# A change to a kernel

A Trainium2 kernel in raw Bass. Each change is traced through the code before it is run; then its result is given, and at the end why.

## The inputs

From the reference program:

~~~python
kernel_name = 'mk_macaron_d4_jaxref_r8_4f9ed2'
~~~

The reference program's inputs, by name, type and shape:

~~~text
L0_attn_x: float32 [4, 256, 256]
L0_attn_w_qkv: float32 [256, 768]
L0_attn_w_out: float32 [256, 256]
L0_attn_ln_scale: float32 [16]
L0_attn_ln_bias: float32 [16]
L0_ffn_lut: float32 [16]
L0_ffn_gate_idx: int32 [688, 256]
L0_ffn_up_idx: int32 [688, 256]
L0_ffn_down_idx: int32 [256, 688]
L1_attn_freqs: float32 [256, 32, 2]
L1_attn_wq_w: float32 [2048, 256]
L1_attn_wq_b: float32 [2048]
L1_attn_wkv_a_w: float32 [64, 256]
L1_attn_wkv_b_w: float32 [4096, 64]
L1_attn_norm_w: float32 [64]
L1_attn_out_w: float32 [256, 2048]
L1_attn_out_b: float32 [256]
L1_ffn_W_router: float32 [256, 8]
L1_ffn_We_gate: float32 [8, 256, 176]
L1_ffn_We_up: float32 [8, 256, 176]
L1_ffn_We_down: float32 [8, 176, 256]
L1_ffn_Ws_gate: float32 [256, 352]
L1_ffn_Ws_up: float32 [256, 352]
L1_ffn_Ws_down: float32 [352, 256]
L2_attn_Wq: float32 [256, 2048]
L2_attn_Wk: float32 [256, 2048]
L2_attn_Wv: float32 [256, 2048]
L2_attn_Wa: float32 [256, 16]
L2_attn_ba: float32 [16]
L2_attn_Wb: float32 [256, 16]
L2_attn_bb: float32 [16]
L2_attn_Wg: float32 [256, 2048]
L2_attn_Wo: float32 [2048, 256]
L2_attn_qcw: float32 [2048, 4]
L2_attn_qcb: float32 [2048]
L2_attn_kcw: float32 [2048, 4]
L2_attn_kcb: float32 [2048]
L2_attn_vcw: float32 [2048, 4]
L2_attn_vcb: float32 [2048]
L2_attn_ln_w: float32 [128]
L2_attn_ln_b: float32 [128]
L2_ffn_gate_w: float32 [64, 256]
L2_ffn_gate_up_proj: float32 [64, 256, 192]
L2_ffn_down_proj: float32 [64, 96, 256]
L2_ffn_shared_gate_w: float32 [192, 256]
L2_ffn_shared_up_w: float32 [192, 256]
L2_ffn_shared_down_w: float32 [256, 192]
L3_attn_wq: float32 [256, 256]
L3_attn_wk: float32 [256, 64]
L3_attn_wv: float32 [256, 64]
L3_attn_wo: float32 [256, 256]
L3_attn_wiq: float32 [256, 16]
L3_attn_wik: float32 [256, 16]
L3_attn_cwa: float32 [16]
L3_attn_cwb: float32 [16]
L3_ffn_w_up_q: int32 [1024, 256]
L3_ffn_w_up_scale: float32 [1024, 4]
L3_ffn_b_up: float32 [1024]
L3_ffn_w_up_lora_a: float32 [256, 16]
L3_ffn_w_up_lora_b: float32 [16, 1024]
L3_ffn_w_down_q: int32 [256, 1024]
L3_ffn_w_down_scale: float32 [256, 16]
L3_ffn_b_down: float32 [256]
L3_ffn_w_down_lora_a: float32 [1024, 16]
L3_ffn_w_down_lora_b: float32 [16, 256]
~~~

## The kernel

This version passes the check below. Parts that the changes do not touch are left out, as marked.

~~~python
import math
from contextlib import ExitStack
import concourse.bass as bass
from concourse import mybir
ALU = mybir.AluOpType
ACT = mybir.ActivationFunctionType
F32 = mybir.dt.float32
I32 = mybir.dt.int32
BF16 = mybir.dt.bfloat16
AX_X = mybir.AxisListType.X
AX_XY = mybir.AxisListType.XY
P = 128
BATCH, SEQ, D = 4, 256, 256
TOKENS = BATCH * SEQ
TILES = TOKENS // P
KC = D // P
HALF = 512
HALVES = TOKENS // HALF
# ... lines 19 to 24 left out
class Stage:
    def __init__(self, nc, name):
        self.nc, self.name, self.ctx, self.sems = nc, name, ExitStack(), []
        self.seen = nc.next_id()
    def __enter__(self):
        return self
    def sb(self, name, shape, dt=F32):
        return self.ctx.enter_context(self.nc.sbuf_tensor(f"{self.name}_{name}_{self.seen}", shape, dt))
    def ps(self, name, shape, dt=F32):
        return self.ctx.enter_context(self.nc.psum_tensor(f"{self.name}_{name}_{self.seen}", shape, dt))
    def sem(self, name):
        s = self.nc.alloc_semaphore(f"{self.name}_{name}_{self.seen}")
        self.sems.append(s)
        return s
    def block(self):
        self.blocks = ExitStack()
        return self.blocks.enter_context(self.nc.Block())
    def __exit__(self, *failed):
        if failed[0] is None:
            self.blocks.close()
            self.nc.clear_and_free_semaphores(self.sems)
            self.nc.all_engine_barrier()
            self.ctx.close()
class Core:
    def __init__(self, nc, ctx):
        def sb(name, shape, dt=F32):
            return ctx.enter_context(nc.sbuf_tensor(name, shape, dt))
# ... lines 52 to 56 left out
        self.before = sb("before", [P, P])
        self.upto = sb("upto", [P, P])
        self.after = sb("after", [P, P])
# ... lines 60 to 81 left out
        loaded = st.sem("loaded")
        filled = st.sem("filled")
        shaped = st.sem("shaped")
        block = st.block()
        @block.sync
        def _(sp):
            sp.dma_start(core.x[:], x_in.rearrange("(t p) d -> p t d", p=P)).then_inc(loaded, 16)
            sp.wait_ge(loaded, 16)
# ... lines 90 to 113 left out
        block = st.block()
        @block.sync
        def _(sp):
            sp.dma_start(out.rearrange("(t p) d -> p t d", p=P), core.x[:]).then_inc(stored, 16)
            sp.wait_ge(stored, 16)
def norm_stage(nc, core, kept=None, prefetch=None):
# ... lines 120 to 133 left out
        block = st.block()
        if prefetch is not None:
            @block.sync
            def _(sp):
                prefetch(sp)
# ... lines 139 to 155 left out
        def _(act):
            act.wait_ge(mean_var_done, TILES)
            act.activation(sd[:], mean_var[:, :, 1], ACT.Sqrt, bias=core.norm_eps[:]).then_inc(sd_done, 1)
            for h in range(HALVES):
                act.wait_ge(turned, KC * per_half * (h + 1))
                act.copy(core.xnT[:, 0, h * HALF:(h + 1) * HALF], turn[:, 0, h, :])
        @block.tensor
        def _(pe):
            for i in range(WARM):
                pe.matmul(turn[:, i % KC, (i // KC) % HALVES, :], core.ident[:], core.zeros[:, 0:HALF],
                          start=True, stop=True)
            for t in range(TILES):
                pe.wait_ge(xn_ready, t + 1)
                for c in range(KC):
                    pe.transpose(turn[:, c, t // per_half, (t % per_half) * P:(t % per_half + 1) * P],
                                 xn[:, t, c * P:(c + 1) * P], core.ident[:]).then_inc(turned, 1)
LUT = 16
# ... lines 173 to 178 left out
        gate = [st.sb(f"gate{h}", [F0, HALF]) for h in range(HALVES)]
# ... lines 180 to 182 left out
        ps_up = [st.ps(f"ps_up{h}", [P, HALF]) for h in range(HALVES)]
        ps_down = [[st.ps(f"ps_down{c}{h}", [P, HALF]) for h in range(HALVES)] for c in range(KC)]
        turn_banks = (ps_gate[0], ps_up[0], ps_gate[1], ps_up[1])
        up_done = st.sem("up_done")
        silu_done = st.sem("silu_done")
        hidden_ready = st.sem("hidden_ready")
        down_done = st.sem("down_done")
        sums_ready = [st.sem(f"sums_ready{c}") for c in range(KC)]
        turned = st.sem("turned")
        block = st.block()
# ... lines 193 to 258 left out
def l0_decode_ffn_stage(nc, core, name, w, lut, in_idx, out_idx, idle=None):
    N = IN0 + D
    OPERANDS = ((0, 1), (2,), (3, 4), (5,), (6, 7), (8,), (9, 10), (11,), (12, 13), (14, 15))
    PARTS = (range(0, 4), range(4, 7), range(7, 10))
# ... lines 263 to 265 left out
        gate = st.sb("gate", [F0, HALF])
        hidden = [st.sb(f"hidden{b}", [F0, TOKENS]) for b in range(2)]
        sums = st.sb("sums", [P, KC, TOKENS])
        table = st.sb("table", [P, LUT])
# ... lines 270 to 273 left out
        ps_up = st.ps("ps_up", [P, HALF])
        ps_w = [st.ps(f"ps_w{i}", [P, HALF]) for i in range(2)]
        ps_down = [[st.ps(f"ps_down{c}{h}", [P, HALF]) for h in range(HALVES)] for c in range(KC)]
# ... lines 277 to 285 left out
        up_done = st.sem("up_done")
        silu_done = st.sem("silu_done")
        hidden_ready = st.sem("hidden_ready")
        down_done = st.sem("down_done")
        sums_ready = [st.sem(f"sums_ready{c}") for c in range(KC)]
        turned = st.sem("turned")
        block = st.block()
        @block.sync
        def _(sp):
            sp.dma_start(table[:], lut.partition_broadcast(P)).then_inc(table_loaded, 16)
            sp.wait_ge(zeroed, 1)
            for u in range(UNITS0):
                sp.dma_start(idx[:, u, 0:IN0], in_idx[u]).then_inc(idx_loaded[u], 16)
                sp.dma_start(idx[0:F0, u, IN0:N], out_idx[u]).then_inc(idx_loaded[u], 16)
            if idle is not None:
                idle(sp)
        @block.gpsimd
        def _(pool):
            pool.memset(idx[64:P, :, IN0:N], 0).then_inc(zeroed, 1)
# ... lines 305 to 430 left out
HEAD = 16
# ... lines 432 to 443 left out
        loaded = st.sem("loaded")
        projected = st.sem("projected")
# ... lines 446 to 450 left out
        block = st.block()
# ... lines 452 to 456 left out
        def _(sp):
            sp.dma_start(w[:], weights.rearrange("(c p) n -> p c n", p=P)).then_inc(loaded, 16)
            sp.dma_start(angle[:], angles).then_inc(loaded, 16)
# ... lines 460 to 483 left out
        def _(pool):
            pool.wait_ge(loaded, 32)
            for t in range(TILES):
                pool.wait_ge(raw_ready, t + 1)
                if t >= 2:
                    pool.wait_ge(turned, 2 * (t - 1))
                pool.tensor_tensor(by_sin[t % 2][:].rearrange("p (n j) -> p n j", j=HALF_HEAD),
                                   raw[t % 2][:].rearrange("p (n j) -> p n j", j=HALF_HEAD),
                                   factor(t, 1), ALU.mult).then_inc(sin_ready, 1)
# ... lines 493 to 513 left out
def turn_stage(nc, core, name, src, chunks, dst, affine=None):
    with Stage(nc, name) as st:
        columns = st.sb("columns", [P, 2])
        loaded = st.sem("loaded")
        banks = [st.ps(f"bank{b}", [P, 4, P]) for b in range(4)]
        turned = st.sem("turned")
        copied = [st.sem(f"copied{e}") for e in range(2)]
        block = st.block()
        if affine is not None:
            @block.sync
            def _(sp):
                sp.dma_start(columns[:], affine).then_inc(loaded, 16)
        @block.tensor
        def _(pe):
            for t in range(TILES):
                if t >= 4:
                    pe.wait_ge(copied[t % 2], (t - 4) // 2 + 1)
                for c in range(chunks):
                    tr = pe.transpose(banks[t % 4][:, c, :], src[:, t, c * P:(c + 1) * P], core.ident[:])
                tr.then_inc(turned, 1)
# ... lines 534 to 560 left out
        banks = [st.ps(f"bank{q}", [P, 2, D]) for q in range(4)]
        loaded = st.sem("loaded")
        projected = st.sem("projected")
        block = st.block()
        @block.sync
        def _(sp):
            sp.dma_start(w[:], weights.rearrange("(c p) n -> p c n", p=P)).then_inc(loaded, 16)
        @block.tensor
        def _(pe):
            pe.wait_ge(loaded, 16)
            for t in range(TILES):
                for c in range(KC):
                    mm = pe.matmul(banks[t // 2][:, t % 2, :], oT[:, c, t * P:(t + 1) * P], w[:, c, :],
                                   start=(c == 0), stop=(c == KC - 1))
                mm.then_inc(projected, 1)
        @block.vector
        def _(dve):
            for q in range(4):
                dve.wait_ge(projected, 2 * q + 2)
                dve.tensor_tensor(core.x[:, 2 * q:2 * q + 2, :], core.x[:, 2 * q:2 * q + 2, :],
                                  banks[q][:], ALU.add)
def l0_head_norm_stage(nc, core, qk):
    PER = 2
    STEPS = TILES // PER
    ROWS = PER * 2 * HEADS
# ... lines 586 to 598 left out
        scaled = st.sem("scaled")
        block = st.block()
# ... lines 601 to 625 left out
        def _(act):
            for s in range(STEPS):
                act.wait_ge(centred, s + 1)
                if s >= 2:
                    act.wait_ge(spread_ready, s - 1)
                act.activation(squares[s % 2][:], heads(s), ACT.Square).then_inc(squared, 1)
                act.wait_ge(spread_ready, s + 1)
                act.activation(sd[s][:], spread[s][:], ACT.Sqrt, bias=core.norm_eps[:],
                               scale=1.0 / HEAD).then_inc(sd_ready, 1)
def l0_attention(nc, core, weights, angles, head_rows, affine, w_out):
    WIDE = 32
    GROUP = P // HEAD
    ROWS = P // WIDE
    with ExitStack() as ctx:
        def sb(name, shape):
            return ctx.enter_context(nc.sbuf_tensor(f"l0a_{name}", shape, F32))
        v1 = sb("v1", [P, TILES, HEADS, WIDE])
        qkT = sb("qkT", [P, 2 * KC, TOKENS])
        with nc.sbuf_tensor("l0a_qk", [P, TILES, 2 * D], F32) as qk:
# ... lines 645 to 649 left out
        with Stage(nc, "l0_heads") as st:
            own = st.sb("own", [P, GROUP])
            own_k = [st.sb(f"own_k{i}", [P, ROWS, TOKENS]) for i in range(2)]
            NB = 3
# ... lines 654 to 673 left out
            PAIRS = BATCH * HEADS // 2
# ... lines 675 to 679 left out
            def _(sp):
                sp.dma_start(own[:], head_rows).then_inc(own_loaded, 16)
# ... lines 682 to 789 left out
        oT = sb("oT", [P, KC, TOKENS])
# ... lines 791 to 793 left out
    def __init__(self, nc, ctx, name, t, layer, experts, units, f):
        def sb(tensor, shape):
            return ctx.enter_context(nc.sbuf_tensor(f"{name}_{tensor}", shape, F32))
        self.t, self.layer = t, layer
        self.router = sb("router", [P, KC, experts])
        self.shared_in = sb("shared_in", [P, units, KC, 2, f])
        self.shared_out = sb("shared_out", [f, units, D])
        self.router_loaded = nc.alloc_semaphore(f"{name}_router_loaded")
        self.shared_loaded = nc.alloc_semaphore(f"{name}_shared_loaded")
    def load(self, sp):
        t, layer = self.t, self.layer
        sp.dma_start(self.router[:], t[f"{layer}_router"].rearrange("(c p) n -> p c n", p=P)).then_inc(self.router_loaded, 16)
        sp.dma_start(self.shared_in[:], t[f"{layer}_shared_in_w"]).then_inc(self.shared_loaded, 16)
        sp.dma_start(self.shared_out[:], t[f"{layer}_shared_out_w"]).then_inc(self.shared_loaded, 16)
# ... lines 808 to 814 left out
def l1_experts_stage(nc, core, name, t, xn, rows, results, held, idle):
    E = EXPERTS1
# ... lines 817 to 822 left out
    with Stage(nc, name) as st:
# ... lines 824 to 831 left out
        spare = st.sb("spare", [P, 1])
        nth = st.sb("nth", [P, TILES, E])
# ... lines 834 to 851 left out
        w_out = st.sb("w_out", [PART1, E, 2, D])
# ... lines 853 to 858 left out
        gate = [st.sb(f"gate{b}", [P, EXPERT1]) for b in range(2)]
# ... lines 860 to 868 left out
        ranks = bank_h[:, 0:TILES * E]
# ... lines 870 to 906 left out
        block = st.block()
# ... lines 908 to 1072 left out
        def _(dve):
# ... lines 1074 to 1152 left out
            def take_x(i):
# ... lines 1154 to 1158 left out
                if i % CHUNK == 0:
                    chunk = chunks[i // CHUNK]
                    at = slice(chunk.start, chunk.stop)
# ... lines 1162 to 1186 left out
LATENT = 64
# ... lines 1188 to 1191 left out
class L1Weights:
    def __init__(self, nc, ctx):
        def sb(name, shape):
            return ctx.enter_context(nc.sbuf_tensor(f"l1w_{name}", shape, F32))
# ... lines 1196 to 1205 left out
    def load(self, sp, t):
        sp.dma_start(self.wa[:], t["l1_wkv_a"].rearrange("(c p) n -> p c n", p=P)).then_inc(self.small_loaded, 16)
        sp.dma_start(self.gain[:], t["l1_norm_w"].partition_broadcast(P)).then_inc(self.small_loaded, 16)
        sp.dma_start(self.columns[:], t["l1_columns"]).then_inc(self.small_loaded, 16)
        sp.dma_start(self.wk[:], t["l1_wk"]).then_inc(self.small_loaded, 16)
        sp.dma_start(self.wq[:], t["l1_wq"]).then_inc(self.wq_loaded, 16)
        sp.dma_start(self.wv[:], t["l1_wv"]).then_inc(self.wo_loaded, 16)
        sp.dma_start(self.wo[:], t["l1_wo"]).then_inc(self.wo_loaded, 16)
def l1_latent_stage(nc, core, wt, lat, latT, q_fold, q_bias, o_fold):
    SCALE = 1.0 / float(DH1) ** 0.5
    with Stage(nc, "latent") as st:
# ... lines 1217 to 1224 left out
        ps = st.ps("ps", [P, TILES, LATENT])
# ... lines 1226 to 1229 left out
        projected = st.sem("projected")
# ... lines 1231 to 1243 left out
        block = st.block()
# ... lines 1245 to 1261 left out
        def _(pe):
# ... lines 1263 to 1267 left out
            mm.then_inc(projected, 1)
            pe.wait_ge(wk_ready, 1)
            pe.wait_ge(wt.wq_loaded, 16)
            for g in range(4):
                for i in range(2):
                    p = 2 * g + i
                    for c in range(KC):
                        for e in range(2):
                            h = 2 * p + e
                            at = (i * KC + c) * P + e * LATENT
# ... lines 1278 to 1300 left out
        def _(act):
            act.wait_ge(projected, 1)
# ... lines 1303 to 1305 left out
            act.activation(rms[:], total[:], ACT.Sqrt, bias=eps[:], scale=1.0 / LATENT).then_inc(rms_ready, 1)
# ... lines 1307 to 1312 left out
            for e in range(2):
                rows = slice(e * LATENT, (e + 1) * LATENT)
                act.copy(latT[rows, e, HALF:], turn[rows, 1, :])
# ... lines 1316 to 1319 left out
        def _(dve):
# ... lines 1321 to 1325 left out
            dve.tensor_tensor(plain[:], ps[:], inverse[:].unsqueeze(2).broadcast_to([P, TILES, LATENT]),
# ... lines 1327 to 1329 left out
            gain = wt.gain[:].unsqueeze(1).broadcast_to([P, TILES, LATENT])
# ... lines 1331 to 1334 left out
            for e in range(2):
                rows = slice(e * LATENT, (e + 1) * LATENT)
                dve.tensor_copy(q_bias[rows, :], ps_bias[rows, :, e])
            dve.wait_ge(turned, 1)
            dve.wait_ge(cleared, 2)
            for e in range(2):
                rows = slice(e * LATENT, (e + 1) * LATENT)
                dve.tensor_copy(latT[rows, e, 0:HALF], turn[rows, 0, :])
# ... lines 1343 to 1387 stand in the diff
        banks = [st.ps(f"bank{q}", [P, 2, D]) for q in range(4)]
        bias_loaded = st.sem("bias_loaded")
        projected = st.sem("projected")
        bias_added = st.sem("bias_added")
        block = st.block()
        @block.sync
        def _(sp):
            sp.dma_start(row[:], bias.partition_broadcast(P)).then_inc(bias_loaded, 16)
        @block.tensor
        def _(pe):
            for t in range(TILES):
                for p in range(pairs):
                    mm = pe.matmul(banks[t // 2][:, t % 2, :], oT[:, p, t * P:(t + 1) * P], w[:, p, :],
                                   start=(p == 0), stop=(p == pairs - 1))
                mm.then_inc(projected, 1)
        @block.vector
        def _(dve):
            dve.wait_ge(bias_loaded, 16)
            dve.tensor_tensor(core.x[:], core.x[:], row[:].unsqueeze(1).broadcast_to([P, TILES, D]),
                              ALU.add).then_inc(bias_added, 1)
            dve.wait_ge(bias_added, 1)
            for q in range(4):
                dve.wait_ge(projected, 2 * q + 2)
                dve.tensor_tensor(core.x[:, 2 * q:2 * q + 2, :], core.x[:, 2 * q:2 * q + 2, :],
                                  banks[q][:], ALU.add)
def l1_attention(nc, core, wt, b_out, idle):
    UNITS = PAIRS1 * BATCH
    with ExitStack() as ctx:
        def sb(name, shape):
            return ctx.enter_context(nc.sbuf_tensor(f"l1a_{name}", shape, F32))
# ... lines 1418 to 1422 left out
        oT = sb("oT", [P, PAIRS1, TOKENS])
        l1_latent_stage(nc, core, wt, lat, latT, q_fold, q_bias, o_fold)
        with Stage(nc, "l1_heads") as st:
# ... lines 1426 to 1453 left out
            PARTS = ((0, P), (P, 3 * P))
# ... lines 1455 to 1460 left out
            def _(sp):
                idle(sp)
            @block.gpsimd
            def _(pool):
                pool.memset(mask[:], 0.0).then_inc(mask_step, 1)
                pool.wait_ge(mask_step, 1)
                pool.affine_select(out=mask[:, P:], in_=mask[:, P:], compare_op=ALU.is_ge, fill=MASKED, base=0,
                                   pattern=[[-1, P]], channel_multiplier=1).then_inc(mask_ready, 1)
            @block.tensor
            def _(pe):
                def project(j):
# ... lines 1472 to 1529 left out
            def _(act):
                def take_q(j):
# ... lines 1532 to 1535 left out
                    act.activation(qT[p % 2][:, (j % 2) * HALF:(j % 2 + 1) * HALF], ps_q[:], ACT.Identity,
                                   bias=q_bias[:, p:p + 1]).then_inc(q_ready, 1)
                def exps(m):
# ... lines 1539 to 1544 left out
                    for j, (lo, hi) in enumerate(PARTS):
                        at = 2 * j + m % 2
                        act.activation(e[m % 4][:, lo:hi], logit[m % 4][:, lo:hi], ACT.Exp,
                                       bias=shift[:, m % 4, j:j + 1], scale=-1.0,
# ... lines 1549 to 1605 left out
HEADS2 = 16
DH2 = 128
TAPS = 4
# ... lines 1609 to 1611 left out
def l2_decay_stage(nc, core, weights, bias, table, rows_out):
    with Stage(nc, "decay") as st:
        w = st.sb("w", [P, KC, 2 * HEADS2])
        row = st.sb("row", [P, 2 * HEADS2])
# ... lines 1616 to 1621 left out
        rows = st.sb("rows", [P, P])
        ps = st.ps("ps", [P, TILES, 2 * HEADS2])
        banks = [st.ps(f"bank{i}", [P, HALF]) for i in range(4)]
# ... lines 1625 to 1627 left out
        loaded = st.sem("loaded")
        projected = st.sem("projected")
# ... lines 1630 to 1637 left out
        taken = st.sem("taken")
        exp_ready = st.sem("exp_ready")
        step_done = st.sem("step_done")
        block = st.block()
        @block.sync
        def _(sp):
            sp.dma_start(w[:], weights.rearrange("(c p) n -> p c n", p=P)).then_inc(loaded, 16)
            sp.dma_start(row[:], bias.partition_broadcast(P)).then_inc(loaded, 16)
            sp.wait_ge(rows_ready, 1)
            sp.dma_start(rows_out.rearrange("h t p -> (h t) p"), rows[:]).then_inc(stored, 16)
            sp.wait_ge(stored, 16)
        @block.tensor
        def _(pe):
            pe.wait_ge(loaded, 32)
# ... lines 1652 to 1655 left out
            mm.then_inc(projected, 1)
# ... lines 1657 to 1663 left out
        def _(act):
# ... lines 1665 to 1670 left out
            act.activation(size[:], size[:], ACT.Ln, bias=core.ones[:, 0:1]).then_inc(act_step, 1)
            act.wait_ge(summed, 3)
            act.wait_ge(taken, 2)
# ... lines 1674 to 1676 left out
        def _(dve):
            def column(k):
                return table[:, :, k, :].rearrange("p h t -> p t h")
            dve.wait_ge(loaded, 32)
            dve.wait_ge(projected, 1)
# ... lines 1682 to 1691 left out
            dve.tensor_copy(column(LOG_UPTO), upto[:].rearrange("p h t -> p t h")).then_inc(taken, 1)
            dve.wait_ge(summed, 2)
            dve.tensor_copy(column(LOG_BEFORE), ps_before).then_inc(taken, 1)
            dve.wait_ge(turned, 1)
            dve.tensor_copy(rows[:], ps_rows).then_inc(rows_ready, 1)
# ... lines 1697 to 1705 left out
def l2_fill_counts():
# ... lines 1707 to 1715 left out
        for half in range(2):
# ... lines 1717 to 1728 left out
        if more:
            order["b01"] += [("mT", p)]
            order["b02"] += [("mT", p)]
        if h >= 0:
            order["b11"] += [("u", h)]
            order["b12"] += [("o", h)]
# ... lines 1735 to 1741 stand in the diff
    TOP, LOW = slice(0, WIDE), slice(WIDE, P)
    BLOCKS = [slice(q * BK, (q + 1) * BK) for q in range(P // BK)]
    B0, B1, B2, B3 = BLOCKS
    PAIR = 2 * P + BK
    SY = BATCH
    S = range(SY)
    PAD = TAPS - 1
    Q, K, V, G = range(4)
    KK_BANK, MT_BANK, U_BANK = ("b11", "b10"), ("b02", "b01"), ("b01", "b11")
# ... lines 1751 to 1757 stand in the diff
        offset = st.sb("offset", [P, 1])
        log_scale = st.sb("log_scale", [P, 1])
# ... lines 1760 to 1768 stand in the diff
        mz = [st.sb(f"mz{c}", [P, SY, 2, BK]) for c in range(2)]
        mt = [st.sb(f"mt{c}", [P, SY, BK]) for c in range(2)]
        z = [st.sb(f"z{c}", [P, SY, 2 * BK]) for c in range(2)]
        w32 = mt
        w64 = [mz[c][TOP].rearrange("p s a n -> p s (a n)") for c in range(2)]
        Y = [st.sb(f"y{c}", [P, SY, P]) for c in range(2)]
        qk = [st.sb(f"qk{c}", [P, SY, P]) for c in range(2)]
        bv = [st.sb(f"bv{c}", [P, SY, DH2]) for c in range(2)]
        k_end = st.sb("k_end", [P, SY, DH2])
        o_state = k_end
        r = bv[1]
        u = [st.sb(f"u{c}", [P, SY, DH2]) for c in range(2)]
        state = st.sb("state", [P, SY, DH2])
        o = st.sb("o", [P, TILES, DH2])
        on = st.sb("on", [P, TILES, DH2])
        shaped = st.sb("shaped", [P, TOKENS])
# ... lines 1785 to 1788 left out
        bank = [[st.ps(f"bank{c}{i}", [P, SY, P]) for i in range(3)] for c in range(2)]
# ... lines 1790 to 1795 left out
        filled = {x: st.sem(f"filled_{x}") for x in ("p0", "p1", "b00", "b01", "b02", "b10", "b11", "b12")}
        read = {x: st.sem(f"read_{x}") for x in ("p0", "p1", "b00", "b01", "b02", "b10", "b11", "b12")}
# ... lines 1798 to 1812 left out
        block = st.block()
        def columns(h, k, c):
            return table[:, h, k, :].rearrange("p (s c) -> p c s", c=CHUNKS2)[:, c, :]
        def tiles(ap, c):
            return ap.rearrange("p (s c) d -> p c s d", c=CHUNKS2)[:, c]
        def m_first(c, s):
            at = s // 2 * PAIR + s % 2 * P
            return first_of[c][:, at:at + P]
        def first_and_eye(c, s, q):
            at, eye_at = s // 2 * PAIR + s % 2 * P + q.start, s // 2 * PAIR + 2 * P
# ... lines 1823 to 1834 left out
        def _(sp):
            sp.dma_start(gain[:], ln_w.rearrange("(d a) -> d a", a=1)).then_inc(rows_loaded, 16)
            sp.dma_start(offset[:], ln_b.rearrange("(d a) -> d a", a=1)).then_inc(rows_loaded, 16)
            def load_weights(p):
                b = p % 2
                if p >= 2:
                    sp.wait_ge(conv_step, 9 * (p - 1))
                    sp.wait_ge(filled["p1"], nth["p1", "g", p - 2])
                sp.dma_start(conv[b][:], conv_heads[p]).then_inc(w_loaded[b], 16)
                sp.dma_start(w[b][:], w_heads[p]).then_inc(w_loaded[b], 16)
            def load_row(p):
                if p >= 1:
                    sp.wait_ge(gap_ready, 4 * p)
                sp.dma_start(row[:].rearrange("p s c n -> p (s c n)"),
                             rows[p].rearrange("t n -> (t n)").partition_broadcast(P))\
                    .then_inc(row_loaded, 16)
            load_weights(0)
            load_row(0)
            load_weights(1)
            for h in range(HEADS2):
                if h + 1 < HEADS2:
# ... lines 1856 to 1861 stand in the diff
                n = nth[name, what, h]
                if n > 1:
                    pe.wait_ge(read[name], n - 1)
            def project(p, which, what, half):
                b = p % 2
# ... lines 1867 to 2216 left out
        def _(dve):
# ... lines 2218 to 2281 left out
            def normalise(h, some):
                dve.wait_ge(rstd_ready, h + 1)
                if h >= 1:
                    dve.wait_ge(filled["p1"], nth["p1", "o", h - 1])
# ... lines 2286 to 2298 left out
            for q in BLOCKS:
                for c in range(2):
                    for pair in range(2):
                        at = pair * PAIR + 2 * P
# ... lines 2303 to 2310 left out
            for h in range(HEADS2):
                p, more, late = h + 1, h + 1 < HEADS2, h >= 1
# ... lines 2313 to 2349 left out
                dve.tensor_copy(tiles(o[:], 0), bank[0][0][:]).then_inc(read["b00"], 1)
# ... lines 2351 to 2364 left out
                dve.tensor_tensor(tiles(o[:], 1), bank[1][2][:], o_state[:], ALU.add).then_inc(read["b12"], 1)
# ... lines 2366 to 2372 left out
        def _(pool):
            def gaps(p, which):
                pool.wait_ge(row_loaded, 16 * (p + 1))
                for c in range(2):
# ... lines 2377 to 2382 left out
                    across = row[:, :, c, :]
# ... lines 2384 to 2399 left out
            pool.memset(log_scale[:], float(-0.5 * math.log(DH2))).then_inc(constants_ready, 1)
# ... lines 2401 to 2405 left out
            gaps(0, 1)
            for h in range(HEADS2):
                if h + 1 < HEADS2:
                    gaps(h + 1, 0)
                    gaps(h + 1, 1)
# ... lines 2411 to 2423 stand in the diff
    GROUPS = E // EG
    PAIRS = EG // 2
    SETS = 3
    PADS = 8 - TOP2
    UNKNOWN = float(4 * TOKENS)
    BOTH = (slice(0, S), slice(S, P))
    UNITS = HALVES * SHARED2
    with Stage(nc, name) as st:
# ... lines 2432 to 2439 left out
        parts = st.sb("parts", [P, TILES, E, 3], BF16)
        low = st.sb("low", [P, 1], I32)
        high = st.sb("high", [P, TILES], I32)
        number = st.sb("number", [P, S], I32)
# ... lines 2444 to 2452 left out
        nth = st.sb("nth", [P, GROUPS, PAIRS])
        row = st.sb("row", [P, GROUPS, PAIRS])
# ... lines 2455 to 2457 left out
        w_out = [st.sb(f"w_out{b}", [F2, EG, D]) for b in range(SETS)]
        xg = [st.sb(f"xg{b}", [P, PAIRS, D]) for b in range(2)]
        xgT = [st.sb(f"xgT{b}", [P, KC, HALF]) for b in range(2)]
        gate = st.sb("gate", [P, PAIRS, F2])
# ... lines 2462 to 2477 left out
        ROWS = P // PAIRS
# ... lines 2479 to 2522 left out
        block = st.block()
# ... lines 2524 to 2528 left out
        def _(sp):
            def load_in(g):
                sp.dma_start(w_in[g % SETS][:], t["l2_in_w"][g]).then_inc(w_loaded[g % SETS], 16)
            def load_out(g):
                sp.dma_start(w_out[g % SETS][:], t["l2_out_w"][g]).then_inc(w_loaded[g % SETS], 16)
# ... lines 2534 to 2544 left out
            rows = results.rearrange("(t p k) d -> t p k d", p=P, k=TOP2)
            for i in range(TILES):
                if i >= 2 * SETS:
                    sp.wait_ge(back_added, 2 * TOP2)
                sp.dma_start(back[i % (2 * SETS)], rows[i]).then_inc(back_loaded[i], 16)
        @block.gpsimd
        def _(pool):
# ... lines 2552 to 2559 left out
            pool.tensor_copy(parts[:, :, :, 0], low[:].unsqueeze(2).broadcast_to([P, TILES, E])).then_inc(const_ready, 1)
# ... lines 2561 to 2770 left out
        def _(dve):
# ... lines 2772 to 2777 left out
            def one_hot(g, q):
# ... lines 2779 to 2782 left out
                for i in range(0, TILES, TILES // pieces):
                    some = slice(i, i + TILES // pieces)
# ... lines 2785 to 2854 left out
            def add_shared(n):
                dve.wait_ge(shared_down, n + 1)
                part = core.x[:, 2 * n:2 * n + 2, :]
# ... lines 2858 to 2889 left out
            for s in range(UNITS):
                h, u = s // SHARED2, s % SHARED2
                at = slice(h * HALF, (h + 1) * HALF)
# ... lines 2893 to 2901 left out
            for tiles, by_pe in (((0, 1), (2,)), ((3, 4), (5,)), ((6,), (7,))):
                for i in tiles:
                    dve.wait_ge(back_loaded[i], 16)
                for k in range(TOP2):
                    for i in tiles:
                        if k >= 1:
                            dve.wait_ge(back_added, done - len(tiles) + 1)
# ... lines 2909 to 2914 left out
def l1_ffn(nc, core, name, t, n, idle=None):
    with ExitStack() as ctx:
        xn = ctx.enter_context(nc.sbuf_tensor(f"{name}_xn", [P, TILES, ROW1], F32))
        held = Held(nc, ctx, name, t, "l1", EXPERTS1, UNITS1, F1)
        norm_stage(nc, core, xn, prefetch=held.load)
        l1_experts_stage(nc, core, name, t, xn, t["l1_rows"][n], t["l1_results"], held, idle)
def l2_ffn(nc, core, name, t, results):
    with ExitStack() as ctx:
        xn = ctx.enter_context(nc.sbuf_tensor(f"{name}_xn", [P, TILES, D], F32))
        held = Held(nc, ctx, name, t, "l2", EXPERTS2, SHARED2, F2)
        norm_stage(nc, core, xn, prefetch=held.load)
        l2_experts_stage(nc, core, name, t, xn, results, core.cleared, held)
HIDDEN3 = 1024
CHUNKS3 = HIDDEN3 // P
BLOCK3 = 64
RANK3 = 16
KV3 = 4
REP3 = HEADS // KV3
# ... lines 2933 to 3005 stand in the diff
        row = st.sb("row", [P, D])
        hidden = st.sb("hidden", [P, CHUNKS3, TOKENS])
        NB = 4
        ps_up = [st.ps(f"ps_up{i}", [P, HALF]) for i in range(NB)]
        ps_down = [st.ps(f"ps_down{i}", [P, 2, D]) for i in range(4)]
        loaded = st.sem("loaded")
        up_done = st.sem("up_done")
# ... lines 3013 to 3016 left out
        down_done = st.sem("down_done")
        block = st.block()
        @block.sync
        def _(sp):
            sp.dma_start(bias[:], b_up).then_inc(loaded, 16)
            sp.dma_start(row[:], b_down.partition_broadcast(P)).then_inc(loaded, 16)
        @block.tensor
        def _(pe):
            for f in range(CHUNKS3):
                for h in range(HALVES):
# ... lines 3027 to 3029 left out
                    for c in range(KC):
                        mm = pe.matmul(ps_up[n % NB][:], w_up[:, c, f * P:(f + 1) * P],
                                       core.xnT[:, c, h * HALF:(h + 1) * HALF], start=(c == 0), stop=(c == KC - 1))
                    mm.then_inc(up_done, 1)
            for t in range(TILES):
                pe.wait_ge(first_half if t < TILES // 2 else second_half, CHUNKS3)
# ... lines 3036 to 3038 left out
                mm.then_inc(down_done, 1)
        @block.scalar
        def _(act):
            act.wait_ge(loaded, 32)
            for f in range(CHUNKS3):
                act.wait_ge(up_done, HALVES * f + 1)
                act.activation(hidden[:, f, 0:HALF], ps_up[HALVES * f % NB][:], ACT.Relu,
                               bias=bias[:, f:f + 1]).then_inc(first_half, 1)
        @block.vector
        def _(dve):
            dve.wait_ge(loaded, 32)
            dve.tensor_scalar(row[:], row[:], 0.5, None, ALU.mult).then_inc(row_halved, 1)
# ... lines 3051 to 3053 left out
            for f in range(CHUNKS3):
                dve.wait_ge(up_done, HALVES * f + 2)
# ... lines 3056 to 3058 left out
            for q in range(4):
                dve.wait_ge(down_done, 2 * q + 2)
                part = core.x[:, 2 * q:2 * q + 2, :]
                dve.scalar_tensor_tensor(out=part, in0=ps_down[q][:], scalar=0.5, in1=part,
                                         op0=ALU.mult, op1=ALU.add)
def l3_attention(nc, core, weights, angles, head_rows, window, pool_w, w_out):
    SCALE = 1.0 / float(HEAD) ** 0.5
    GROUP = P // HEAD
    with ExitStack() as ctx:
        def sb(name, shape):
            return ctx.enter_context(nc.sbuf_tensor(f"l3a_{name}", shape, F32))
# ... lines 3070 to 3072 left out
        oT = sb("oT", [P, KC, TOKENS])
        rope_qkv_stage(nc, core, "l3_qkv", weights, angles, HEADS + KV3, qk, KV3 * HEAD, lambda t: v[:, t, :, :])
        turn_stage(nc, core, "l3_turn", qk, KC, qT)
        with Stage(nc, "l3_heads") as st:
            taste = st.sb("taste", [P, 2, HEAD])
            rows = st.sb("rows", [P, GROUP])
# ... lines 3079 to 3087 left out
            both = st.sb("both", [P, TILES, 2, KV3])
# ... lines 3089 to 3104 left out
            loaded = st.sem("loaded")
# ... lines 3106 to 3146 left out
            def _(sp):
                sp.dma_start(taste[:], pool_w.partition_broadcast(P)).then_inc(loaded, 16)
                sp.dma_start(rows[:], head_rows).then_inc(loaded, 16)
                sp.dma_start(inside[:], window).then_inc(loaded, 16)
# ... lines 3151 to 3233 left out
            def _(pool):
                pool.wait_ge(loaded, 48)
                pool.tensor_copy(diagonal[:].rearrange("p (h d) -> p h d", d=HEAD), across(rows[:], GROUP, HEAD))\
                    .then_inc(rows_turned, 1)
                for t in range(TILES):
                    pool.wait_ge(w_ready, 1)
                    pool.tensor_tensor(wide(vw[:, t, :]), repeated(v[:, t, :, :]), spread(t), ALU.mult)\
                        .then_inc(vw_ready, 1)
            @block.vector
            def _(dve):
# ... lines 3244 to 3248 left out
                dve.wait_ge(loaded, 48)
# ... lines 3250 to 3308 left out
        project_stage(nc, core, "l3_project", oT, w_out)
def build(nc, t, out):
    with ExitStack() as ctx:
        core = Core(nc, ctx)
        start_stage(nc, core, t["x"])
        with nc.sbuf_tensor("l0_w", [P, UNITS0, IN0 + D], F32) as w:
# ... lines 3315 to 3320 left out
            l0_ffn_stage(nc, core, "l0_ffn_b", w)
        with ExitStack() as l1:
            wt = L1Weights(nc, l1)
            l1_ffn(nc, core, "l1_ffn_a", t, 0, idle=lambda sp: wt.load(sp, t))
            norm_stage(nc, core)
            l1_attention(nc, core, wt, t["l1_bo"], idle=lambda sp: core.clear(sp, t["l2_results"]))
# ... lines 3327 to 3339 stand in the diff
        l3_attention(nc, core, t["l3_qkv"], t["angles"], t["head_rows"], t["l3_window"], t["l3_pool"], t["l3_wo"])
        norm_stage(nc, core)
        l3_ffn_stage(nc, core, "l3_ffn_b", w_up, w_down, t["l3_bias_up"], t["l3_bias_down"])
        end_stage(nc, core, out)
def kernel(**inputs):
# ... lines 3345 to 3349 left out
    def in_units(gate, up, units, f):
        g = gate.reshape(KC, P, units, f)
# ... lines 3352 to 3355 left out
    a = {
        "x": arr("L0_attn_x").reshape(TOKENS, D),
# ... lines 3358 to 3434 left out
    t["l2_results"] = [nc.dram_tensor(f"l2_results{n}", [TOP2 * TOKENS, D], F32, kind="Internal").ap()
                       for n in range(2)]
    t["l2_rows"] = nc.dram_tensor("l2_rows", [HEADS2, TILES, P], F32, kind="Internal").ap()
# ... lines 3438 to 3441 left out
~~~

## The check

Each version is built for the chip and then run in the instruction-level simulator with its race detector on. The run must end, and the outputs must be finite and agree with the reference within bounds. A version can fail by a data race, a semaphore race, a deadlock, NaN or inf, wrong values, a read of memory that it has not written, or a refusal by the build. The simulator fills memory that was never written with NaN and refuses most reads of bytes that still belong to an earlier tile.

## Change 1, to the kernel above

~~~diff
--- before.py
+++ after.py
@@ -1343,45 +1343,111 @@
             for g in (0, 2):
                 dve.wait_ge(o_folded, g + 1)
                 dve.tensor_copy(o_fold[:, 2 * g:2 * g + 2].rearrange("p a n -> p (a n)"), fold[g][:])
-def wide_project_stage(nc, core, name, oT, weights, bias, heads):
+class WideProject:
+    PARTS = 4
+    def __init__(self, nc, weights):
+        self.weights = weights
+        self.per = weights.shape[0] // self.PARTS
+        self.loaded = [nc.alloc_semaphore(f"wide_loaded{i}") for i in range(self.PARTS)]
+    def load(self, sp, i, at):
+        sp.dma_start(at[:].rearrange("p a c n -> p (a c n)").rearrange("p (h d) -> p h d", d=D),
+                     self.weights[i * self.per:(i + 1) * self.per].rearrange("h p d -> p h d")).then_inc(self.loaded[i], 16)
+def wide_project_stage(nc, core, name, oT, project, early, heads, l3):
+    w_up, w_down, up_q, up_scale, up_a, up_b, down_q, down_scale, down_a, down_b = l3
     with Stage(nc, name) as st:
-        w = st.sb("w", [P, heads, D])
-        row = st.sb("row", [P, D])
+        late = [st.sb(f"w{i}", [P, 4, KC, DH2]) for i in range(2)]
+        parts = [t[:].rearrange("p a c n -> p (a c n)").rearrange("p (h d) -> p h d", d=D) for t in (*early, *late)]
+        q_up = st.sb("q_up", [P, KC, HIDDEN3], I32)
+        q_down = st.sb("q_down", [P, CHUNKS3, D], I32)
+        s_up = st.sb("s_up", [P, KC, HIDDEN3])
+        s_down = st.sb("s_down", [P, CHUNKS3, D])
+        a_up = st.sb("a_up", [RANK3, D])
+        b_up = st.sb("b_up", [RANK3, HIDDEN3])
+        a_down = st.sb("a_down", [RANK3, HIDDEN3])
+        b_down = st.sb("b_down", [RANK3, D])
         banks = [st.ps(f"bank{q}", [P, 2, D]) for q in range(4)]
-        PARTS = 4
-        loaded = [st.sem(f"loaded{i}") for i in range(PARTS)]
-        bias_loaded = st.sem("bias_loaded")
+        ranks = [st.ps(f"rank{i}", [P, HALF]) for i in range(4)]
         projected = st.sem("projected")
-        bias_added = st.sem("bias_added")
+        up_loaded = st.sem("up_loaded")
+        down_loaded = st.sem("down_loaded")
+        rank_loaded = st.sem("rank_loaded")
+        up_done = st.sem("up_done")
+        up_added = st.sem("up_added")
+        down_done = st.sem("down_done")
+        scaled = st.sem("scaled")
         block = st.block()
-        per = heads // PARTS
+        per = project.per
+        G = P // BLOCK3
         @block.sync
         def _(sp):
-            for i in range(PARTS):
-                sp.dma_start(w[:, i * per:(i + 1) * per, :],
-                             weights[i * per:(i + 1) * per].rearrange("h p d -> p h d")).then_inc(loaded[i], 16)
-            if bias is not None:
-                sp.dma_start(row[:], bias.partition_broadcast(P)).then_inc(bias_loaded, 16)
+            for i in range(2):
+                project.load(sp, 2 + i, late[i])
+            for dst, src in ((a_up, up_a), (b_up, up_b), (a_down, down_a), (b_down, down_b)):
+                sp.dma_start(dst[:], src).then_inc(rank_loaded, 16)
+            sp.dma_start(q_up[:], up_q.rearrange("(c p) n -> p c n", p=P)).then_inc(up_loaded, 16)
+            for c in range(KC):
+                for j in range(G):
+                    sp.dma_start(s_up[j * BLOCK3:(j + 1) * BLOCK3, c, :],
+                                 up_scale[G * c + j].partition_broadcast(BLOCK3)).then_inc(up_loaded, 16)
+            sp.dma_start(q_down[:], down_q.rearrange("(c p) n -> p c n", p=P)).then_inc(down_loaded, 16)
+            for j in range(G):
+                sp.dma_start(s_down[j * BLOCK3:(j + 1) * BLOCK3, :, :],
+                             down_scale.rearrange("(c j) n -> j c n", j=G)[j].partition_broadcast(BLOCK3))\
+                    .then_inc(down_loaded, 16)
         @block.tensor
         def _(pe):
-            for t in range(TILES):
-                for h in range(heads):
-                    if t == 0 and h % per == 0:
-                        pe.wait_ge(loaded[h // per], 16)
-                    mm = pe.matmul(banks[t // 2][:, t % 2, :], oT[:, h, t * P:(t + 1) * P], w[:, h, :],
+            def add_heads(t, some):
+                for h in some:
+                    mm = pe.matmul(banks[t % 4][:, t // 4, :], oT[:, h, t * P:(t + 1) * P], parts[h // per][:, h % per, :],
                                    start=(h == 0), stop=(h == heads - 1))
-                mm.then_inc(projected, 1)
+                if heads - 1 in some:
+                    mm.then_inc(projected, 1)
+            for half in range(2):
+                some = range(half * heads // 2, (half + 1) * heads // 2)
+                for i in (2 * half, 2 * half + 1):
+                    pe.wait_ge(project.loaded[i], 16)
+                for t in range(TILES // 2):
+                    add_heads(t, some)
+            pe.wait_ge(rank_loaded, 64)
+            for c in range(KC):
+                for h in range(2):
+                    mm = pe.matmul(ranks[2 * c + h][:], a_up[:, c * P:(c + 1) * P],
+                                   b_up[:, h * HALF:(h + 1) * HALF], start=True, stop=True)
+            mm.then_inc(up_done, 1)
+            for t in range(TILES // 2, TILES):
+                add_heads(t, range(heads))
+                if t == TILES // 2 + 1:
+                    pe.wait_ge(up_added, 4)
+                    for c in range(CHUNKS3):
+                        mm = pe.matmul(ranks[c // 2][:, c % 2 * D:(c % 2 + 1) * D], a_down[:, c * P:(c + 1) * P], b_down[:],
+                                       start=True, stop=True)
+                    mm.then_inc(down_done, 1)
         @block.vector
         def _(dve):
-            if bias is not None:
-                dve.wait_ge(bias_loaded, 16)
-                dve.tensor_tensor(core.x[:], core.x[:], row[:].unsqueeze(1).broadcast_to([P, TILES, D]),
-                                  ALU.add).then_inc(bias_added, 1)
-                dve.wait_ge(bias_added, 1)
-            for q in range(4):
-                dve.wait_ge(projected, 2 * q + 2)
-                dve.tensor_tensor(core.x[:, 2 * q:2 * q + 2, :], core.x[:, 2 * q:2 * q + 2, :],
-                                  banks[q][:], ALU.add)
+            def add(tiles):
+                for t in tiles:
+                    dve.wait_ge(projected, t + 1)
+                    dve.tensor_tensor(core.x[:, t, :], core.x[:, t, :], banks[t % 4][:, t // 4, :], ALU.add)
+            dve.wait_ge(up_loaded, 16 * (1 + KC * G))
+            dve.scalar_tensor_tensor(out=w_up[:], in0=q_up[:], scalar=-7.5, in1=s_up[:],
+                                     op0=ALU.add, op1=ALU.mult).then_inc(scaled, 1)
+            dve.wait_ge(down_loaded, 16 * (1 + G))
+            dve.scalar_tensor_tensor(out=w_down[:], in0=q_down[:], scalar=-7.5, in1=s_down[:],
+                                     op0=ALU.add, op1=ALU.mult).then_inc(scaled, 1)
+            add(range(TILES // 2))
+            dve.wait_ge(scaled, 1)
+            dve.wait_ge(up_done, 1)
+            for c in range(KC):
+                for h in range(2):
+                    part = w_up[:, c, h * HALF:(h + 1) * HALF]
+                    dve.tensor_tensor(part, part, ranks[2 * c + h][:], ALU.add).then_inc(up_added, 1)
+            add(range(TILES // 2, TILES // 2 + 2))
+            dve.wait_ge(scaled, 2)
+            dve.wait_ge(down_done, 1)
+            for i in range(4):
+                part = w_down[:, 2 * i:2 * i + 2, :]
+                dve.tensor_tensor(part, part, ranks[i][:].rearrange("p (c d) -> p c d", d=D), ALU.add)
+            add(range(TILES // 2 + 2, TILES))
 def pair_project_stage(nc, core, name, oT, w, bias, pairs):
     with Stage(nc, name) as st:
         row = st.sb("row", [P, D])
@@ -1735,7 +1801,7 @@
     for half in range(2):
         order[f"p{half}"] += [("o", HEADS2 - 1)]
     return {(bank, what, h): n + 1 for bank, uses in order.items() for n, (what, h) in enumerate(uses)}
-def l2_heads_stage(nc, core, w_heads, conv_heads, table, rows, ln_w, ln_b, oT):
+def l2_heads_stage(nc, core, w_heads, conv_heads, table, rows, ln_w, ln_b, oT, w, spare, project):
     LEVELS = LEVELS2
     BK = P // 4
     WIDE = P // 2
@@ -1751,7 +1817,6 @@
     DONE_BEFORE = -1e30
     nth = l2_fill_counts()
     with Stage(nc, "l2_heads") as st:
-        w = [st.sb(f"w{b}", [P, 4, KC, DH2]) for b in range(2)]
         conv = [st.sb(f"conv{b}", [P, 3, TAPS + 1]) for b in range(2)]
         row = st.sb("row", [P, BATCH, CHUNKS2, P])
         gain = st.sb("gain", [P, 1])
@@ -1760,9 +1825,9 @@
         minus_half = st.sb("minus_half", [P, TILES])
         padded = [st.sb(f"padded{i}", [P, BATCH, PAD + SEQ]) for i in range(3)]
         taps = [st.sb(f"taps{i}", [P, BATCH, SEQ]) for i in range(3)]
-        feat = [[st.sb(f"feat{i}{b}", [P, TOKENS]) for b in range(2)] for i in range(2)]
+        feat = [[spare[0][:, b, :] for b in range(2)], [st.sb(f"feat1{b}", [P, TOKENS]) for b in range(2)]]
         feat.append([st.sb("feat2", [P, TOKENS])] * 2)
-        gate = [st.sb(f"gate{b}", [P, TOKENS]) for b in range(2)]
+        gate = [spare[1][:, b * CHUNKS3 // 2:(b + 1) * CHUNKS3 // 2, :].rearrange("p c d -> p (c d)") for b in range(2)]
         e1 = [st.sb(f"e1{c}", [P, SY, P]) for c in range(2)]
         e2 = [st.sb(f"e2{c}", [P, SY, P]) for c in range(2)]
         first_of = [st.sb(f"first{c}", [P, 2 * PAIR + 2 * P]) for c in range(2)]
@@ -1856,6 +1921,9 @@
                     load_row(h + 1)
                 if h + 2 < HEADS2:
                     load_weights(h + 2)
+            for b in range(2):
+                sp.wait_ge(filled["p1"], nth["p1", "g", HEADS2 - 2 + b])
+                project.load(sp, b, w[b])
         @block.tensor
         def _(pe):
             def begin(name, what, h):
@@ -2411,13 +2479,15 @@
                 if h >= 1:
                     invert(h - 1)
             invert(HEADS2 - 1)
-def l2_attention(nc, core, rows, w_gates, b_gates, w_heads, conv_heads, ln_w, ln_b, w_out):
+def l2_attention(nc, core, rows, w_gates, b_gates, w_heads, conv_heads, ln_w, ln_b, w_out, l3):
     with ExitStack() as ctx:
         oT = ctx.enter_context(nc.sbuf_tensor("l2a_oT", [P, HEADS2, TOKENS], F32))
+        w = [ctx.enter_context(nc.sbuf_tensor(f"l2a_w{b}", [P, 4, KC, DH2], F32)) for b in range(2)]
+        project = WideProject(nc, w_out)
         with nc.sbuf_tensor("l2a_table", [P, HEADS2, COLUMNS, TILES], F32) as table:
             l2_decay_stage(nc, core, w_gates, b_gates, table, rows)
-            l2_heads_stage(nc, core, w_heads, conv_heads, table, rows, ln_w, ln_b, oT)
-        wide_project_stage(nc, core, "l2_project", oT, w_out, None, HEADS2)
+            l2_heads_stage(nc, core, w_heads, conv_heads, table, rows, ln_w, ln_b, oT, w, l3[:2], project)
+        wide_project_stage(nc, core, "l2_project", oT, project, w, HEADS2, l3)
 def l2_experts_stage(nc, core, name, t, xn, results, cleared, held):
     E, S = EXPERTS2, CAPACITY2
     EG = HALF // S
@@ -2933,73 +3003,6 @@
 WIN = 16
 BLOCKS3 = SEQ // WIN
 PER3 = P // WIN
-def l3_decode_stage(nc, core, w_up, w_down, up_q, up_scale, up_a, up_b, down_q, down_scale, down_a, down_b):
-    with Stage(nc, "l3_decode") as st:
-        q_up = st.sb("q_up", [P, KC, HIDDEN3], I32)
-        q_down = st.sb("q_down", [P, CHUNKS3, D], I32)
-        s_up = st.sb("s_up", [P, KC, HIDDEN3])
-        s_down = st.sb("s_down", [P, CHUNKS3, D])
-        a_up = st.sb("a_up", [RANK3, D])
-        b_up = st.sb("b_up", [RANK3, HIDDEN3])
-        a_down = st.sb("a_down", [RANK3, HIDDEN3])
-        b_down = st.sb("b_down", [RANK3, D])
-        ps_up = [st.ps(f"ps_up{i}", [P, HALF]) for i in range(4)]
-        ps_down = [st.ps(f"ps_down{i}", [P, 2, D]) for i in range(4)]
-        up_loaded = st.sem("up_loaded")
-        down_loaded = st.sem("down_loaded")
-        rank_loaded = st.sem("rank_loaded")
-        up_done = st.sem("up_done")
-        down_done = st.sem("down_done")
-        scaled = st.sem("scaled")
-        block = st.block()
-        G = P // BLOCK3
-        @block.sync
-        def _(sp):
-            for dst, src in ((a_up, up_a), (b_up, up_b), (a_down, down_a), (b_down, down_b)):
-                sp.dma_start(dst[:], src).then_inc(rank_loaded, 16)
-            sp.dma_start(q_up[:], up_q.rearrange("(c p) n -> p c n", p=P)).then_inc(up_loaded, 16)
-            for c in range(KC):
-                for j in range(G):
-                    sp.dma_start(s_up[j * BLOCK3:(j + 1) * BLOCK3, c, :],
-                                 up_scale[G * c + j].partition_broadcast(BLOCK3)).then_inc(up_loaded, 16)
-        @block.scalar
-        def _(act):
-            act.dma_start(q_down[:], down_q.rearrange("(c p) n -> p c n", p=P)).then_inc(down_loaded, 16)
-            for j in range(G):
-                act.dma_start(s_down[j * BLOCK3:(j + 1) * BLOCK3, :, :],
-                              down_scale.rearrange("(c j) n -> j c n", j=G)[j].partition_broadcast(BLOCK3))\
-                    .then_inc(down_loaded, 16)
-        @block.tensor
-        def _(pe):
-            pe.wait_ge(rank_loaded, 64)
-            for c in range(KC):
-                for h in range(2):
-                    mm = pe.matmul(ps_up[2 * c + h][:], a_up[:, c * P:(c + 1) * P],
-                                   b_up[:, h * HALF:(h + 1) * HALF], start=True, stop=True)
-            mm.then_inc(up_done, 1)
-            for c in range(CHUNKS3):
-                mm = pe.matmul(ps_down[c // 2][:, c % 2, :], a_down[:, c * P:(c + 1) * P], b_down[:],
-                               start=True, stop=True)
-            mm.then_inc(down_done, 1)
-        @block.vector
-        def _(dve):
-            dve.wait_ge(up_loaded, 16 * (1 + KC * G))
-            dve.scalar_tensor_tensor(out=w_up[:], in0=q_up[:], scalar=-7.5, in1=s_up[:],
-                                     op0=ALU.add, op1=ALU.mult).then_inc(scaled, 1)
-            dve.wait_ge(down_loaded, 16 * (1 + G))
-            dve.scalar_tensor_tensor(out=w_down[:], in0=q_down[:], scalar=-7.5, in1=s_down[:],
-                                     op0=ALU.add, op1=ALU.mult).then_inc(scaled, 1)
-            dve.wait_ge(scaled, 1)
-            dve.wait_ge(up_done, 1)
-            for c in range(KC):
-                for h in range(2):
-                    part = w_up[:, c, h * HALF:(h + 1) * HALF]
-                    dve.tensor_tensor(part, part, ps_up[2 * c + h][:], ALU.add)
-            dve.wait_ge(scaled, 2)
-            dve.wait_ge(down_done, 1)
-            for i in range(4):
-                part = w_down[:, 2 * i:2 * i + 2, :]
-                dve.tensor_tensor(part, part, ps_down[i][:], ALU.add)
 def l3_ffn_stage(nc, core, name, w_up, w_down, b_up, b_down):
     with Stage(nc, name) as st:
         bias = st.sb("bias", [P, CHUNKS3])
@@ -3327,13 +3330,13 @@
         l1_ffn(nc, core, "l1_ffn_b", t, 1)
         l2_ffn(nc, core, "l2_ffn_a", t, t["l2_results"][0])
         norm_stage(nc, core)
-        l2_attention(nc, core, t["l2_rows"], t["l2_w_gates"], t["l2_b_gates"], t["l2_w_heads"], t["l2_conv"],
-                     t["l2_ln_w"], t["l2_ln_b"], t["l2_wo"])
-        l2_ffn(nc, core, "l2_ffn_b", t, t["l2_results"][1])
         w_up = ctx.enter_context(nc.sbuf_tensor("l3_w_up", [P, KC, HIDDEN3], F32))
         w_down = ctx.enter_context(nc.sbuf_tensor("l3_w_down", [P, CHUNKS3, D], F32))
-        l3_decode_stage(nc, core, w_up, w_down, *(t[f"l3_{k}"] for k in (
-            "up_q", "up_scale", "up_a", "up_b", "down_q", "down_scale", "down_a", "down_b_rank")))
+        l2_attention(nc, core, t["l2_rows"], t["l2_w_gates"], t["l2_b_gates"], t["l2_w_heads"], t["l2_conv"],
+                     t["l2_ln_w"], t["l2_ln_b"], t["l2_wo"],
+                     (w_up, w_down, *(t[f"l3_{k}"] for k in ("up_q", "up_scale", "up_a", "up_b",
+                                                             "down_q", "down_scale", "down_a", "down_b_rank"))))
+        l2_ffn(nc, core, "l2_ffn_b", t, t["l2_results"][1])
         norm_stage(nc, core)
         l3_ffn_stage(nc, core, "l3_ffn_a", w_up, w_down, t["l3_bias_up"], t["l3_bias_down"])
         norm_stage(nc, core)
~~~

### Trace

1. Hunks in order.
 - `wide_project_stage` is rewritten around a `WideProject` holder. It has four semaphores `wide_loaded0..3`, two early weight buffers passed in, and two `late` buffers. Decoding of layer 3 weights is merged in, with PSUM `banks` (4) and `ranks` (4).
 - `l2_heads_stage` takes `w`, `spare` and `project`. Its own `w`, `feat[0]` and `gate` tensors go, and `feat[0]`/`gate` become views of `w_up`/`w_down`.
 - Two `project.load` calls are added at the end of its sync queue.
 - `l2_attention` allocates `w` and the holder.
 - `l3_decode_stage` is removed.
 - `build` allocates `w_up`, `w_down` before `l2_attention`.

2. Are the views the right shape? `w_up` is [128, 2, 1024], so `spare[0][:, b, :]` is [128, 1024], equal to `[P, TOKENS]`. For `gate`, `b * CHUNKS3 // 2` gives 0 and 4, and the ends are 4 and 8. Four chunks of 256 merge contiguously to 1024. The two halves are disjoint. The bodies using `feat` and `gate` are left out; ordinary slicing works on either form.

3. Who writes `w_up` last before layer 3 reads it? The heads stage uses it as scratch. `Stage.__exit__` then runs `nc.all_engine_barrier()`, and the new stage overwrites the whole of both tensors with `out=w_up[:]` and `out=w_down[:]`. `l2_ffn_b`, now in between, is not given them. No stale scratch survives.

4. Early weights: `weights.shape[0]` is 16 heads, so `per` is 4. A `w[b]` row is 4*2*128 = 1024 elements, that is 4 heads of 256, which matches `p (h d)`. Is the old content finished with? Buffer 0 last holds head 14, buffer 1 head 15. The sync queue waits `filled["p1"]` at `nth["p1", "g", 14]`, then 15. This is the same kind of wait that `load_weights(p)` makes for head p-2 before overwriting the same buffer. The projections themselves are left out, so the claim rests on that matching guard. Both reads and writes are then ordered through the PE semaphore.

5. Do those loads survive the stage's exit? Their semaphores come from `nc.alloc_semaphore` directly and are not in `self.sems`, so they are not cleared. `l2a_w` belongs to the outer `ExitStack`, so it is not freed. The PE later does `pe.wait_ge(project.loaded[i], 16)`, one DMA per semaphore, so 16 means landed. The late pair loads into stage buffers after the barrier and has its own semaphores.

6. Space. The heads stage loses 8 KiB of `feat[0]`, 8 KiB of `gate` and 8 KiB of `w`, and gains 16 KiB plus 8 KiB outside. `l2_ffn_b` gains 16 KiB; its full total cannot be formed from the printed lines. The wide stage holds `oT` 64 KiB, `w` and `late` 16, quantised and scale tensors 32, rank factors 10, `w_up`/`w_down` 16 and the core tensors, below 208 KiB on what is printed. PSUM is 4 + 4 banks of 2 KiB, all eight.

7. PE groups, first pass. For half 0, t = 0..3, heads 0..7 go to `banks[t % 4][:, t // 4, :]`, that is slot 0 of banks 0..3. For half 1 heads 8..15 are added without `start`. Four groups are open at once, but each has its own bank. The Trainium skill says that a `first_mm` clears the bits of its whole bank; no other group is open in that bank, so no partial sum is lost. `projected` rises to 1, 2, 3, 4.

8. PE, second pass. After the rank matmuls into `ranks`, t = 4 writes bank 0 slot 1 and t = 5 bank 1 slot 1, then `pe.wait_ge(up_added, 4)`, then t = 6 and 7 write banks 2 and 3. The `start` of t = 4 clears only bits, so slot 0 data of t = 0 remains readable. Values are right.

9. Does this deadlock? The DVE needs `projected` 4 and `up_done` 1 before giving `up_added` 4, both given before the PE's wait. `add` of tiles 4 and 5 needs `projected` 6, incremented before that same wait. `down_done` follows `up_added`. Nothing closes a cycle.

10. `ranks` reuse: the down products overwrite `ranks[c // 2]` only after `up_added` is 4, i.e. all four DVE readers finished. The final reads wait for `down_done`, on the last matmul in the order the PE completes. `scaled` is waited at 1 and at 2 on the DVE itself before each in-place add. Those read-after-write pairs are ordered.

11. Now bank 0 between the engines. The DVE reads slot 0 in `add(range(TILES // 2))`: `dve.wait_ge(projected, t + 1)` orders it after the PE's t = 0. What orders that read before the PE's t = 4 write to slot 1 of the same bank? Between t = 3 and t = 4 the PE has only `pe.wait_ge(rank_loaded, 64)`, set by DMAs. `up_added` is awaited only after `add_heads(5, ...)`. The DVE does its adds after `up_loaded` and `down_loaded`, several DMAs whose time is not bound to the PE. So reads of bank 0 (t = 0) and bank 1 (t = 1) are unordered with the writes of t = 4 and t = 5.

12. Is that a fault when the columns are disjoint? The Trainium skill's PSUM page states that a TensorE write and a VectorE read in one bank and quadrant at the same time collide whichever columns they touch, and that guarding goes by bank and quadrant (by bank is the simple version), not by address. Both accesses cover all 128 partitions. The old loop had slots of tiles 2q and 2q+1 in bank q and waited for `2 * q + 2`, so the bank was complete before it was read; the new mapping lost that. Banks 2 and 3 are safe: tiles 6 and 7 follow `up_added` 4, which follows the DVE's reads of tiles 2 and 3. Reads of tiles 4 and 5 have no later writer.

13. How likely is it to be seen? In a typical timing the DVE adds each tile soon after `projected` rises, while the PE is on its rank matmuls, so the two accesses may not coincide. The missing order stands anyway, and a detector that works by ordering and by bank reports it.

14. Weighing: shapes, sources, weight buffers, semaphores and `ranks` all close. What remains is the unguarded bank shared by tiles 0 and 4, and by 1 and 5. The forecast is a race report on a PSUM bank; the doubt is whether the detector goes by bank or only by bytes.

Verdict before the run: it fails with a data race (chance of passing: 36 in 100).

### Result

The version failed with a data race.

~~~text
PsumBankConflict: PSUM bank conflict (core 0): PE WRITE(l2_project_bank0_25361) and the earlier DVE READ(l2_project_bank0_25361) both use PSUM bank 0, partitions 0-31, and nothing orders them: the earlier instruction is DVE instruction #2703 and engine PE is only synchronized with DVE instructions through #2700.
Prior Instruction I-25534 : DVE TensorTensor wait:S[l2_project_projected_25361]>=1 out=[dt.float32@x_set:[[2048, 128], [1, 256]]] in=[dt.float32@x_set:[[2048, 128], [1, 256]], dt.float32@l2_project_bank0_25361_set:[[512, 128], [1, 256]]] op=AluOpType.add 
Current Instruction I-25454 :  PE Matmult out=[dt.float32@l2_project_bank0_25361_set+256:[[512, 128], [1, 256]]] in=[dt.float32@l2a_w0_set:[[1024, 128], [1, 256]], dt.float32@l2a_oT_set+512:[[16384, 128], [1, 128]]] start_tensor_calc=True stop_tensor_calc=False tile_size=(128, 128) tile_position=(0, 0) 
~~~

## Trying a fix

Step 11 found this fault: DVE #2703, waiting `projected>=1`, reads tile 0 from bank 0; the PE write at `bank0+256` with `oT+512` is tile 4, head 0. PE knows DVE only through #2700. A repair can count the adds and make PE await the matching one.

~~~diff
--- before.py
+++ after.py
@@ -1374,4 +1374,5 @@
         up_done = st.sem("up_done")
         up_added = st.sem("up_added")
+        added = st.sem("added")
         down_done = st.sem("down_done")
         scaled = st.sem("scaled")
@@ -1416,4 +1417,5 @@
             mm.then_inc(up_done, 1)
             for t in range(TILES // 2, TILES):
+                pe.wait_ge(added, t - TILES // 2 + 1)
                 add_heads(t, range(heads))
                 if t == TILES // 2 + 1:
@@ -1428,5 +1430,6 @@
                 for t in tiles:
                     dve.wait_ge(projected, t + 1)
-                    dve.tensor_tensor(core.x[:, t, :], core.x[:, t, :], banks[t % 4][:, t // 4, :], ALU.add)
+                    dve.tensor_tensor(core.x[:, t, :], core.x[:, t, :], banks[t % 4][:, t // 4, :],
+                                      ALU.add).then_inc(added, 1)
             dve.wait_ge(up_loaded, 16 * (1 + KC * G))
             dve.scalar_tensor_tensor(out=w_up[:], in0=q_up[:], scalar=-7.5, in1=s_up[:],
~~~

Tiles 4 to 7 now wait for `added` 1 to 4, so each write follows the DVE read of its bank. Those adds need only `projected` 1 to 4 and DMA loads, all independent of the new waits, so no cycle forms. Later increments stay ordered on the DVE. One semaphore is added and no memory. The remaining risk is a fault in left-out lines or in later stages that the early stop hid. Chance of passing: 88 in 100.

The patched version passed the check.

The run confirms that ordering each later write to a bank behind the add that reads it clears the report; the patched version was not run on a chip. The patch cures the fault. It gives up an overlap: tiles 4 and 5 can no longer start while the DVE still waits for, or scales, the layer 3 weights. For tiles 6 and 7 the wait repeats what `up_added` 4 already orders.

## Why change 1 failed

The deciding rule comes from the Trainium skill's PSUM page: a TensorE write and a VectorE read in one bank and quadrant at the same time collide, disjoint columns included.

Before the change, tiles 2q and 2q+1 filled bank q, the DVE waited for `2 * q + 2` before reading it, and the PE did not return to it. On a chip an overlap raises `PSUM_COLLISION` and mostly returns wrong data to the reader; whether the two overlap there was not run.

The trace in hindsight. The forecast of the trace was right. Step 11 decided it by asking what orders the DVE's read of slot 0 before tile 4's write; step 12 supplied the bank rule. Step 12's safe cases hold on recount: `up_added` 4 follows the adds of tiles 0 to 3 in the DVE's program. The typical timing of step 13 does not follow from the code: the adds also come after `up_loaded`, `down_loaded` and both scalings, so they need not come soon after `projected` rises.

The result settles the doubt of step 14: the checker goes by bank and partitions, not only by bytes. The clash on bank 1, tiles 1 and 5, follows from the code but is not in the message; the patched version covers it with `added` at 2.

Steps 2 and 4 rested on left-out bodies, and step 6 on a total that could not be formed; the patched version keeps those lines and passes.

To carry over. When a change alters which tiles share a PSUM bank, or lets a matrix write return to a bank after another engine has begun reading it, find the wait on the TensorE queue that follows that reader's completion; disjoint columns give no protection, while different 32-partition quadrants of the bank do.
